# Double-buffering the split context operand in the closing slots, and reordering the output projection around the feed-forward work

A Trainium2 kernel in raw Bass, reviewed for correctness before it was run.

## The reference

~~~python
import numpy as np
import jax
import jax.numpy as jnp
def _softmax(x, axis=-1):
    return jax.nn.softmax(x, axis=axis)
def _gelu(x):
    return jax.nn.gelu(x, approximate=True)
def _silu(x):
    return jax.nn.silu(x)
def _sigmoid(x):
    return jax.nn.sigmoid(x)
def _layernorm(x, axis=-1, eps=1e-05):
    m = jnp.mean(x, axis=axis, keepdims=True)
    v = jnp.var(x, axis=axis, keepdims=True)
    return (x - m) / jnp.sqrt(v + eps)
def _scatter_add(tgt, idx, src, axis=0):
    return tgt.at[idx].add(src)
def _segment_sum(src, seg, n):
    return jax.ops.segment_sum(src, seg, n)
kernel_name = 'mk_sandwich_d1_jaxref_r4_5beb32'
def setup_inputs(seed: int=0):
    np.random.seed(seed)
    _w = jnp.asarray
    def _L0_attn_setup():
        import jax, jax.numpy as jnp
        import numpy as np
        B, S, D = (2, 512, 256)
        H, P = (16, 64)
        NUM_OUT = 256
        key = jax.random.key(seed)
        ks = jax.random.split(key, 9)
        sc = 0.05
        return {'x': jax.random.normal(ks[0], (B, S, D), jnp.float32), 'q_w': jax.random.normal(ks[1], (H, P, D), jnp.float32) * sc, 'q_b': jax.random.normal(ks[2], (H, 1, P), jnp.float32) * sc, 'k_w': jax.random.normal(ks[3], (H, P, D), jnp.float32) * sc, 'k_b': jax.random.normal(ks[4], (H, 1, P), jnp.float32) * sc, 'v_w': jax.random.normal(ks[5], (H, P, D), jnp.float32) * sc, 'v_b': jax.random.normal(ks[6], (H, 1, P), jnp.float32) * sc, 'l_w': jax.random.normal(ks[7], (NUM_OUT, P * H), jnp.float32) * sc, 'l_b': jax.random.normal(ks[8], (1, NUM_OUT), jnp.float32) * sc}
    _L0_attn_in = _L0_attn_setup()
    def _L0_ffn_setup():
        import jax, jax.numpy as jnp
        import numpy as np
        DIM = 256
        def _reference_tuple_inner(x, W_r, W_k, W_v, mu_r, mu_k):
            B, T, C = x.shape
            x_prev = jnp.concatenate([jnp.zeros((B, 1, C), x.dtype), x[:, :-1, :]], axis=1)
            xr = mu_r * x + (1.0 - mu_r) * x_prev
            xk = mu_k * x + (1.0 - mu_k) * x_prev
            r = jax.nn.sigmoid(jnp.einsum('btc,dc->btd', xr, W_r))
            k = jnp.einsum('btc,dc->btd', xk, W_k)
            k_act = jnp.square(jax.nn.relu(k))
            out = r * jnp.einsum('btc,dc->btd', k_act, W_v)
            new_state = x[:, -1, :]
            return (out, new_state)
        key = jax.random.key(seed)
        ks = jax.random.split(key, 6)
        B, T, C = (8, 512, DIM)
        x = jax.random.normal(ks[0], (B, T, C), dtype=jnp.float32)
        s = 1.0 / np.sqrt(C)
        W_r = jax.random.uniform(ks[1], (C, C), jnp.float32, -s, s)
        W_k = jax.random.uniform(ks[2], (C, C), jnp.float32, -s, s)
        W_v = jax.random.uniform(ks[3], (C, C), jnp.float32, -s, s)
        mu_r = jax.random.uniform(ks[4], (C,), jnp.float32)
        mu_k = jax.random.uniform(ks[5], (C,), jnp.float32)
        return {'x': x, 'W_r': W_r, 'W_k': W_k, 'W_v': W_v, 'mu_r': mu_r, 'mu_k': mu_k}
    _L0_ffn_in = _L0_ffn_setup()
    _d = {'L0_attn_x': _L0_attn_in['x'], 'L0_attn_q_w': _L0_attn_in['q_w'], 'L0_attn_q_b': _L0_attn_in['q_b'], 'L0_attn_k_w': _L0_attn_in['k_w'], 'L0_attn_k_b': _L0_attn_in['k_b'], 'L0_attn_v_w': _L0_attn_in['v_w'], 'L0_attn_v_b': _L0_attn_in['v_b'], 'L0_attn_l_w': _L0_attn_in['l_w'], 'L0_attn_l_b': _L0_attn_in['l_b'], 'L0_ffn_W_r': _L0_ffn_in['W_r'], 'L0_ffn_W_k': _L0_ffn_in['W_k'], 'L0_ffn_W_v': _L0_ffn_in['W_v'], 'L0_ffn_mu_r': _L0_ffn_in['mu_r'], 'L0_ffn_mu_k': _L0_ffn_in['mu_k']}
    _x0 = _d['L0_attn_x']
    _d['L0_attn_x'] = jax.random.normal(jax.random.fold_in(jax.random.key(seed), 1), (8, 1024, 256), dtype=_x0.dtype)
    del _x0
    return _d
def reference(L0_attn_x, L0_attn_q_w, L0_attn_q_b, L0_attn_k_w, L0_attn_k_b, L0_attn_v_w, L0_attn_v_b, L0_attn_l_w, L0_attn_l_b, L0_ffn_W_r, L0_ffn_W_k, L0_ffn_W_v, L0_ffn_mu_r, L0_ffn_mu_k):
    def _L0_attn_ref(x, q_w, q_b, k_w, k_b, v_w, v_b, l_w, l_b):
        import jax, jax.numpy as jnp
        import numpy as np
        B, S, D = (2, 512, 256)
        H, P = (16, 64)
        NUM_OUT = 256
        q = jnp.einsum('bsd,hpd->bhsp', x, q_w) + q_b
        k = jnp.einsum('bsd,hpd->bhsp', x, k_w) + k_b
        v = jnp.einsum('bsd,hpd->bhsp', x, v_w) + v_b
        scores = jnp.einsum('bhqp,bhkp->bhqk', q, k) / jnp.sqrt(jnp.float32(P))
        attn = jax.nn.softmax(scores, axis=2)
        ctx = jnp.einsum('bhqk,bhkp->bqhp', attn, v)
        concat = ctx.reshape(ctx.shape[0], ctx.shape[1], H * P)
        out = concat @ l_w.T + l_b
        return out
    def _L0_ffn_ref(x, W_r, W_k, W_v, mu_r, mu_k):
        import jax, jax.numpy as jnp
        import numpy as np
        DIM = 256
        def _reference_tuple_inner(x, W_r, W_k, W_v, mu_r, mu_k):
            B, T, C = x.shape
            x_prev = jnp.concatenate([jnp.zeros((B, 1, C), x.dtype), x[:, :-1, :]], axis=1)
            xr = mu_r * x + (1.0 - mu_r) * x_prev
            xk = mu_k * x + (1.0 - mu_k) * x_prev
            r = jax.nn.sigmoid(jnp.einsum('btc,dc->btd', xr, W_r))
            k = jnp.einsum('btc,dc->btd', xk, W_k)
            k_act = jnp.square(jax.nn.relu(k))
            out = r * jnp.einsum('btc,dc->btd', k_act, W_v)
            new_state = x[:, -1, :]
            return (out, new_state)
        return _reference_tuple_inner(x, W_r, W_k, W_v, mu_r, mu_k)[0]
    x = L0_attn_x
    x = x + _layernorm(_L0_attn_ref(_layernorm(x, axis=-1), L0_attn_q_w, L0_attn_q_b, L0_attn_k_w, L0_attn_k_b, L0_attn_v_w, L0_attn_v_b, L0_attn_l_w, L0_attn_l_b), axis=-1)
    x = x + _layernorm(_L0_ffn_ref(_layernorm(x, axis=-1), L0_ffn_W_r, L0_ffn_W_k, L0_ffn_W_v, L0_ffn_mu_r, L0_ffn_mu_k), axis=-1)
    return x
_drawn_inputs = setup_inputs
def setup_inputs(seed=0):
    import zlib
    import numpy as np
    out = dict(_drawn_inputs(seed))
    spreads = {}
    factors = {}
    for name, (base, spread) in spreads.items():
        noise = np.random.default_rng([zlib.crc32(name.encode()), seed]).standard_normal(out[name].shape)
        drawn = base * np.exp(spread * noise) if base else spread * noise
        out[name] = jnp.asarray(drawn.astype(out[name].dtype))
    for name, factor in factors.items():
        out[name] = (out[name] * factor).astype(out[name].dtype)
    return out
~~~

## The kernel before

This version passed the check below.

Parts that the change does not touch are left out, as marked.

~~~python
from contextlib import ExitStack
import concourse.bass as bass
from concourse import mybir
F32 = mybir.dt.float32
F32R = mybir.dt.float32r
ALU = mybir.AluOpType
ACT = mybir.ActivationFunctionType
AX = mybir.AxisListType
P = 128
HALF = 512
EPS = 1e-5
def attention_ffn_block(nc, x, wqk, bqk, wv, vb, wl, lb, ffn, mu, out, v_scr, c_scr):
    tokens, D = x.shape
    PAIRS = wqk.shape[0] - 1
    HP = PAIRS * P
    Dh = P // 2
    S = 1024
    B = tokens // S
    KT = S // P
    DC = D // P
    SLOTS = B * PAIRS
    assert PAIRS == 8 and KT == 8 and DC == 2 and S == 2 * HALF and B >= 3
# ... lines 23 to 26 left out
    with ExitStack() as ctx:
        def sb(name, shape, dt=F32):
            return ctx.enter_context(nc.sbuf_tensor(name, shape, dt))
        def sem(name):
            return ctx.enter_context(nc.semaphore(name))
# ... lines 32 to 75 left out
        score = [ctx.enter_context(nc.psum_tensor(f"score{h}", [P, S], F32)) for h in range(2)]
        context = ctx.enter_context(nc.psum_tensor("context", [P, S], F32))
        side = [ctx.enter_context(nc.psum_tensor(f"side{j}", [P, HALF], F32)) for j in range(2)]
# ... lines 79 to 102 left out
        IN = "stats mean norm high low v0 v1".split()
        POST = "bias stats mean norm x1 x1_stats x1_mean y".split()
        MIX = "diff mix high".split()
        TAIL = "square high gate product stats mean norm out".split()
        FF = "relu exp sum".split()
        AHEAD = {
            "pe": ((context_done, 2), (xn_transposed, 1), (v_done, 2), (qk_done, 4), (att_done, 1),
                   (y_transposed, 1), (ffr_done, 1), (ffv_done, 1)),
            "dve": ((in_step, len(IN)), (post_step, len(POST)), (mix_step, len(MIX)), (tail_step, 2 * len(TAIL))),
            "act": ((exp_done, 2), (xt_done, 1), (c_out_done, 1)),
            "pool": ((v_scaled_done, 8), (lo_done, 2), (w_lo_done, 1), (c_lo_done, 1), (ka_lo_done, 1)),
            "sp": ((v_out_dma, 16), (q_dma, 32), (c_out_dma, 16), (out_dma, 16)),
        }
        sp_passed, pool_passed, act_passed, dve_passed = sems("sp_passed pool_passed act_passed dve_passed")
        def exp_at(i, kt, h):
            return i * 16 + (kt * 2 + h + 3)
        def context_at(i, kt):
            return i * 8 + (kt + 3)
        def in_at(i, step):
            return i * len(IN) + (IN.index(step) + 1 + len(IN))
        def post_at(n, step):
            return n * len(POST) + (POST.index(step) + 1 + len(POST))
        def mix_at(n, step):
            return n * len(MIX) + (MIX.index(step) + 1 + len(MIX))
        def tail_at(n, step):
            return n * len(TAIL) + (TAIL.index(step) + 1 + 2 * len(TAIL))
        def ff_at(n, step):
            return n * len(FF) + (FF.index(step) + 1)
        def y_at(n, step):
            return n * 2 + step
        QK = (("k", 0), ("q", 0), ("q", 1), ("k", 1))
        def f_at(n, u):
            return n * 4 + (u + 1)
        def hi_at(n, u):
            return n * 4 + (u + 1)
        def lo_at(n, u):
            return n * 4 + (u + 3)
        def qk_at(n, u):
            return n * 4 + (u + 5)
        def v_at(i, c):
            return i * 2 + (c + 3)
        class Slot:
            def __init__(self, i, b, p, par, qk=True, pre=True, post=True, tail=True, more=True):
                self.i, self.b, self.p, self.par, self.more = i, b, p, par, more
                self.qk, self.pre, self.post, self.tail = qk, pre, post, tail
        def walk(fori, first_tiles, slot, last_slot):
            first_tiles()
            with fori(0, 4) as q:
                for par in range(2):
                    slot(Slot(q * 2 + par, 0, q * 2 + par, par, post=False, tail=False))
            slot(Slot(8, 1, 0, 0, tail=False))
            slot(Slot(9, 1, 1, 1))
            with fori(0, 3) as q:
# ... lines 156 to 162 left out
            with fori(0, 3) as q:
                for par in range(2):
                    slot(Slot(q * 2 + (first + par), B - 1, q * 2 + par, par, pre=False))
            slot(Slot(first + 6, B - 1, 6, 0, pre=False))
            slot(Slot(first + 7, B - 1, 7, 1, pre=False, qk=False, more=False))
            last_slot(first, first - 1, None, 1)
            with fori(0, 3) as q:
                for par in range(2):
                    last_slot(q * 2 + (first + 1 + par), q * 2 + (first + par), q * 2 + (first - 1 + par), par)
            last_slot(first + 7, first + 6, first + 5, 0, more=False)
            last_slot(None, SLOTS - 1, SLOTS - 2, 1)
            last_slot(None, None, SLOTS - 1, 0)
        def halves(c):
            return slice(c * HALF, (c + 1) * HALF)
        def head_rows(h):
            return slice(h * Dh, (h + 1) * Dh)
        raw = e_ring[:, :, :].rearrange("p a c -> p (a c)")
        raw_wl = raw[:, 0:2 * S].rearrange("p (g d) -> p g d", d=D)
        raw_ffn = raw[:, 2 * S:2 * S + 3 * DC * D].rearrange("p (w c) -> p w c", w=3)
        raw_x = raw[:, 2 * S:4 * S].rearrange("p (t d) -> p t d", d=D)
        def first_tile(t):
            return raw_x[:, t, :]
        def first_bank(t, c):
            return (context, score[1])[t % 2][:, halves(c)]
        def first_transposed(t):
            bank = side[t - 6][:, :] if t >= 6 else (score[0], score[1], context)[t // 2][:, halves(t % 2)]
            return bank[:, 0:D]
        SIDE0, SIDE1, LAST_K, LAST_R, LAST_Y = range(5)
        banks = [side[0][:, :], side[1][:, :], context[:, 0:HALF], context[:, HALF:S], score[0][:, 0:HALF]]
        OUT_PARTS = ((0, 2), (2, 5), (5, 8))
        block = ctx.enter_context(nc.Block())
        @block.sync
        def _(sp):
            for s, n in AHEAD["sp"]:
                sp.sem_inc(s, n)
            for g in range(2):
                sp.dma_start(first_tile(slice(4 * g, 4 * g + 4)),
                             x_tiles[4 * g:4 * g + 4].rearrange("n p d -> p n d")).then_inc(first_x_dma[g], 16)
            sp.dma_start(e_ring[:, 0:2, :], wv).then_inc(wv_dma, 16)
            sp.dma_start(v_bias[:, :], vb.partition_broadcast(P)).then_inc(bias_dma, 16)
            sp.dma_start(qk_bias[:, :, :], bqk).then_inc(bias_dma, 16)
            sp.dma_start(l_bias[:, :], lb.partition_broadcast(P)).then_inc(bias_dma, 16)
            sp.dma_start(mu_sb[:, :, :], mu).then_inc(bias_dma, 16)
            def load_x(i):
                sp.wait_ge(xn_transposed, i + 1)
                sp.sem_inc(sp_passed, 1)
                sp.dma_start(x_n[:, :], x_tiles[i + 8]).then_inc(x_in_dma, 16)
            def load_w(n, pair):
                sp.wait_ge(w_lo_done, n + 1)
                sp.sem_inc(sp_passed, 1)
                sp.dma_start(w_raw[:, :, :], wqk[pair]).then_inc(w_raw_dma, 16)
# ... lines 214 to 235 left out
            def load_context(n, stored):
                sp.wait_ge(c_lo_done, n + 1)
                sp.sem_inc(sp_passed, 1)
                sp.wait_ge(c_out_dma, stored)
                sp.sem_inc(sp_passed, 1)
                sp.dma_start(c_in[:, :, :], c_scr_tiles[n]).then_inc(c_in_dma, 16)
            def load_residual(n, par):
                sp.wait_ge(tail_step, tail_at(n - 2, "out"))
# ... lines 244 to 263 left out
            def slot(s):
# ... lines 265 to 272 left out
                if s.pre:
                    store_v(s.i, s.b + 1, s.p)
                    sp.wait_ge(v_out_dma, s.i * 16 + 32)
                    sp.sem_inc(sp_passed, 1)
                if s.more:
                    load_v(s.i + 1, 1 - s.par)
                if s.qk:
                    move_k(s.i + 1, 1 - s.par, 0)
                    move_q(s.i + 1, 1 - s.par)
            def last_slot(n, a, o, par, more=True):
                if n is not None and o is None:
                    load_context(n, 16 * SLOTS + 16)
                if n is not None and more:
                    load_context(n + 1, 16 * SLOTS + 16)
                if n is not None:
# ... lines 288 to 293 left out
        def _(pool):
# ... lines 295 to 304 left out
            pool.wait_ge(pool_ready, 2)
            def low(out, full, high):
                return pool.tensor_tensor(out, full, high.bitcast(F32), ALU.subtract)
            def power(row, sem_, at, done, n):
                pool.wait_ge(sem_, at)
                pool.sem_inc(pool_passed, 1)
                pool.tensor_tensor(var_eps[:, row:row + 1], mean_var[:, row, 1:2], eps[:, :], ALU.add).then_inc(done, 1)
# ... lines 312 to 315 left out
            def split_w(n):
# ... lines 317 to 319 left out
                pool.sem_inc(pool_passed, 1)
                low(w_lo[:, :, :], w_raw[:, :, :], w_hi[:, :, :]).then_inc(w_lo_done, 1)
            def split_qk(n, par, u):
                pool.wait_ge(hi_done, hi_at(n, u))
# ... lines 324 to 327 left out
                    pool.sem_inc(pool_passed, 1)
                for h, done in enumerate((lo_first, lo_done)):
                    rows = head_rows(h)
                    if kind == "q":
                        low(q_lo[rows, halves(c)], qk_f[rows, u % 2, :],
                            q_st[rows, par, h, halves(c)]).then_inc(done, 1)
                    else:
                        low(k_sw[rows, par, h, halves(c)], qk_f[rows, u % 2, :],
                            k_st[rows, par, h, halves(c)]).then_inc(done, 1)
                    pool.wait_ge(done, n * 4 + (u + 1) if h == 0 else lo_at(n, u))
                    pool.sem_inc(pool_passed, 1)
            def scale_v(s, kt):
                pool.wait_ge(inv_done, s.i * 8 + (kt + 1))
                pool.sem_inc(pool_passed, 1)
                if kt == 0:
                    pool.wait_ge(v_pair_dma, s.i * 16 + 16)
                    pool.sem_inc(pool_passed, 1)
                pool.tensor_tensor(v_scaled[:, kt % 2, :].rearrange("p (h c) -> p h c", h=2),
                                   v_pair[:, s.par, kt, :].rearrange("p (h c) -> p h c", h=2),
                                   e_inv[:, kt % 2, :].unsqueeze(2).broadcast_to([P, 2, Dh]),
                                   ALU.mult).then_inc(v_scaled_done, 1)
            def split_context(n):
                pool.wait_ge(c_hi_done, n + 1)
                pool.sem_inc(pool_passed, 1)
                pool.wait_ge(att_done, n + 1)
                pool.sem_inc(pool_passed, 1)
                low(c_lo[:, :, :], c_in[:, :, :], c_hi[:, :, :]).then_inc(c_lo_done, 1)
            def split_ka(n):
                pool.wait_ge(tail_step, tail_at(n, "high"))
                pool.sem_inc(pool_passed, 1)
                low(ka_lo[:, :, :], k_sq[:, :, :], ka_hi[:, :, :]).then_inc(ka_lo_done, 1)
            def split_mix(n):
                pool.wait_ge(mix_step, mix_at(n, "high"))
                pool.sem_inc(pool_passed, 1)
                low(mix_lo[:, :, :, :], mix[:, :, :, :], mix_hi[:, :, :, :]).then_inc(mix_lo_done, 1)
            def first_tiles():
                for g in range(2):
                    tiles = slice(4 * g, 4 * g + 4)
                    pool.wait_ge(first_moments, 4 * g + 4)
                    pool.tensor_tensor(first_eps[:, tiles].unsqueeze(2), first_mean[:, tiles, 1:2],
                                       eps[:, :].unsqueeze(1).broadcast_to([P, 4, 1]),
                                       ALU.add).then_inc(first_power, 1)
                    pool.wait_ge(first_power, 2 * g + 1)
                    pool.tensor_tensor(first_rstd[:, tiles], first_eps[:, tiles], neg_half[:, :].broadcast_to([P, 4]),
                                       ALU.pow).then_inc(first_power, 1)
                split_w(0)
                for u in range(3):
                    split_qk(0, 0, u)
# ... lines 376 to 383 left out
            def slot(s):
                n, o = s.i - 8, s.i - 9
                for kt in range(KT):
# ... lines 387 to 395 left out
                    if kt == 2 and s.qk:
                        split_w(s.i + 1)
                    if kt == 2 and s.post:
                        split_context(n)
                    if kt == 3 and s.tail:
                        split_mix(o)
                    if kt == 5 and s.tail:
                        split_ka(o)
                    if 3 <= kt <= 5 and s.qk:
                        split_qk(s.i + 1, 1 - s.par, kt - 3)
                    if kt == 6 and s.tail:
                        power_ff(o)
            def last_slot(n, a, o, par, more=True):
                if n is not None and o is None:
                    split_context(n)
                if a is not None:
                    power_att(a)
                if o is not None:
                    split_ka(o)
                if a is not None:
                    power_x1(a)
                if o is not None:
                    power_ff(o)
                if a is not None:
                    split_mix(a)
                if n is not None and more:
                    split_context(n + 1)
            walk(pool.Fori, first_tiles, slot, last_slot)
        @block.scalar
        def _(act):
            for s, n in AHEAD["act"]:
                act.sem_inc(s, n)
            act.wait_ge(bias_dma, 64)
            act.activation(qk_bias[:, 0, :], qk_bias[:, 0, :], ACT.Copy, scale=Dh ** -0.5).then_inc(bias_ready, 1)
            act.wait_ge(bias_ready, 1)
            def high_w(n):
                act.wait_ge(w_raw_dma, n * 16 + 16)
                act.wait_ge(qk_done, qk_at(n - 1, 3))
                act.activation(w_hi[:, :, :], w_raw[:, :, :], ACT.Copy).then_inc(w_hi_done, 1)
            def keep_xt(i, buf, t):
                act.wait_ge(in_step, in_at(i, "low"))
                act.sem_inc(act_passed, 1)
                for dst, src in ((xt_hi, xn_hi), (xt_lo, xn_lo)):
                    last = act.activation(dst[:, buf, :, bass.ts(t, P)], src[:, :, :].bitcast(F32), ACT.Copy)
                last.then_inc(xt_done, 1)
            def full_qk(n, pair, u):
                act.wait_ge(qk_done, qk_at(n, u))
                act.wait_ge(lo_done, lo_at(n, u - 2))
                act.sem_inc(act_passed, 1)
                act.activation(qk_f[:, u % 2, :], side[1][:, :], ACT.Identity,
                               bias=qk_bias[:, "qk".index(QK[u][0]), bass.ds(pair, 1)],
                               scale=Dh ** -0.5 if QK[u][0] == "q" else 1.0).then_inc(f_done, 1)
            def high_qk(n, par, u):
                kind, c = QK[u]
                act.wait_ge(f_done, f_at(n, u))
                for h in range(2):
                    last = act.activation((q_st if kind == "q" else k_st)[head_rows(h), par, h, halves(c)],
                                          qk_f[head_rows(h), u % 2, :], ACT.Copy)
                last.then_inc(hi_done, 1)
            def exps(i, kt):
                for h in range(2):
# ... lines 457 to 466 left out
            def ff_gate(n, bank):
# ... lines 468 to 470 left out
                act.wait_ge(ff_step, ff_at(n, "exp"))
                act.activation(gate[:, :], gate[:, :], ACT.Copy, bias=1.0).then_inc(ff_step, 1)
            def keep_y(n, t, bank):
                act.wait_ge(mix_step, mix_at(n - 1, "mix"))
                act.sem_inc(act_passed, 1)
                act.activation(y_t[:, :, 0:1], y_t[:, :, P:P + 1], ACT.Copy,
                               scale=not_first[:, bass.ds(t, 1)]).then_inc(y_step, 1)
                act.wait_ge(y_transposed, n + 2)
                act.wait_ge(y_step, y_at(n, 1))
                act.activation(y_t[:, :, 1:P + 1], banks[bank][:, 0:D].rearrange("p (c t) -> p c t", c=DC),
                               ACT.Copy).then_inc(y_step, 1)
            def keep_context(i):
                act.wait_ge(context_done, context_at(i, 7))
                act.wait_ge(c_out_dma, i * 16 + 16)
                act.activation(c_out[:, :], context[:, :], ACT.Copy).then_inc(c_out_done, 1)
            def store_context(i, b, p):
                act.wait_ge(c_out_done, i + 2)
# ... lines 488 to 492 left out
            def first_tiles():
                high_w(0)
                for t in range(KT):
                    act.wait_ge(first_t, t + 1)
                    act.activation(xt_hi[:, 0, :, bass.ts(t, P)],
                                   first_transposed(t).rearrange("p (c t) -> p c t", c=DC),
                                   ACT.Copy).then_inc(first_high, 1)
                act.wait_ge(wv_dma, 16)
                act.activation(wv_hi[:, :, :], e_ring[:, 0:2, :], ACT.Copy).then_inc(wv_high, 1)
                for u in range(3):
                    full_qk(0, 0, u)
                    high_qk(0, 0, u)
                act.wait_ge(wl_dma, 16)
                act.activation(wl_hi[:, :, :], raw_wl, ACT.Copy).then_inc(weights_high, 1)
                act.wait_ge(ffn_dma, 16)
                act.activation(ffn_hi[:, :, :, :].rearrange("p w c d -> p w (c d)"), raw_ffn,
                               ACT.Copy).then_inc(weights_high, 1)
                act.wait_ge(weights_split, 1)
                for d in first_v_dma:
                    act.wait_ge(d, 16 * KT // 2)
                exps(0, 0)
            def slot(s):
                n, o = s.i - 8, s.i - 9
                for kt in range(KT):
# ... lines 517 to 519 left out
                    if kt == 2 and s.tail:
                        keep_y(o, s.p, SIDE0)
                    if kt == 4 and s.tail:
                        ff_relu(o, SIDE0)
                    if kt == 5 and s.tail:
                        ff_gate(o, SIDE0)
                    if 3 <= kt <= 5 and s.qk:
                        full_qk(s.i + 1, s.p + 1, kt - 3)
                        high_qk(s.i + 1, 1 - s.par, kt - 3)
                    if kt < KT - 1:
                        exps(s.i, kt + 1)
                    elif s.more:
                        exps(s.i + 1, 0)
                    if kt == 1 and s.pre:
                        keep_xt(s.i, (s.b + 1) % 2, s.p)
                    if kt == 1 and s.qk:
                        high_w(s.i + 1)
                keep_context(s.i)
                store_context(s.i, s.b, s.p)
                if s.tail:
                    store_out(o)
            def high_context(n):
                act.wait_ge(c_in_dma, n * 16 + 16)
                act.wait_ge(att_done, n + 1)
                act.activation(c_hi[:, :, :], c_in[:, :, :], ACT.Copy).then_inc(c_hi_done, 1)
            def last_slot(n, a, o, par, more=True):
                if n is not None and o is None:
                    high_context(n)
                if o is not None:
                    ff_relu(o, LAST_K)
                    ff_gate(o, LAST_R)
                if n is not None and more:
                    high_context(n + 1)
                if a is not None:
                    keep_y(a, a - (SLOTS - 9), LAST_Y)
                if o is not None:
                    store_out(o)
            walk(act.Fori, first_tiles, slot, last_slot)
        @block.vector
        def _(dve):
            for s, n in AHEAD["dve"]:
                dve.sem_inc(s, n)
            dve.memset(y_t[:, :, :], 0.0)
            def high(out, full):
                return dve.tensor_copy(out, full)
            def low(out, full, high_part):
                return dve.tensor_tensor(out, full, high_part.bitcast(F32), ALU.subtract)
            def moments(row, src, sem_, at_src, at_stats):
                if at_src is not None:
                    dve.wait_ge(sem_, at_src)
                dve.bn_stats(stats[:, row, :], src).then_inc(sem_, 1)
                dve.wait_ge(sem_, at_stats)
                dve.sem_inc(dve_passed, 1)
                dve.bn_aggr(mean_var[:, row, :], stats[:, row, :]).then_inc(sem_, 1)
            def normalise(out, src, row):
                return dve.tensor_scalar(out, src, mean_var[:, row, 0:1], rstd[:, row:row + 1],
                                         ALU.subtract, ALU.mult)
            def in_moments(i):
# ... lines 578 to 582 left out
            def in_split(i):
# ... lines 584 to 588 left out
                dve.wait_ge(in_step, in_at(i, "high"))
                low(xn_lo[:, :, :], xn, xn_hi[:, :, :]).then_inc(in_step, 1)
            def in_v(i, c):
                dve.wait_ge(v_done, v_at(i, c))
# ... lines 593 to 596 left out
            def maxima(i, kt):
                for h in range(2):
                    dve.wait_ge(scores_done, i * 16 + (kt * 2 + h + 1))
                    dve.reduce_max(neg_max[:, kt % 2, h:h + 1], score[h][:, :], AX.X,
                                   negate=True).then_inc(max_done, 1)
            def inverse(i, kt):
                dve.wait_ge(exp_done, exp_at(i, kt, 1))
                dve.reciprocal(e_inv[:, kt % 2, :], e_sum[:, kt % 2, :]).then_inc(inv_done, 1)
            def post_high_context(n):
                dve.wait_ge(c_in_dma, n * 16 + 16)
                dve.wait_ge(att_done, n + 1)
                high(c_hi[:, :, :], c_in[:, :, :]).then_inc(c_hi_done, 1)
            def post_attention(n):
                dve.wait_ge(att_done, n + 2)
                dve.wait_ge(y_transposed, n + 1)
                dve.tensor_tensor(att[:, :], side[0][:, 0:D], l_bias[:, :], ALU.add).then_inc(post_step, 1)
# ... lines 613 to 623 left out
            def post_mix(n):
# ... lines 625 to 629 left out
                for w in range(2):
                    for c in range(DC):
                        last = dve.scalar_tensor_tensor(mix[:, w, c, :], mix[:, 1, c, :], mu_sb[:, w, c:c + 1],
                                                        y_t[:, c, 0:P], ALU.mult, ALU.add)
                last.then_inc(mix_step, 1)
                dve.wait_ge(mix_step, mix_at(n, "mix"))
                high(mix_hi[:, :, :, :], mix[:, :, :, :]).then_inc(mix_step, 1)
# ... lines 637 to 656 left out
            def first_tiles():
# ... lines 658 to 670 left out
                for t in range(KT):
                    dve.wait_ge(first_high, t + 1)
                    low(xt_lo[:, 0, :, bass.ts(t, P)], first_transposed(t).rearrange("p (c t) -> p c t", c=DC),
                        xt_hi[:, 0, :, bass.ts(t, P)]).then_inc(first_low, 1)
                dve.wait_ge(wv_high, 1)
                low(wv_lo[:, :, :], e_ring[:, 0:2, :], wv_hi[:, :, :]).then_inc(wv_split, 1)
                dve.wait_ge(bias_dma, 64)
                for t in range(KT):
# ... lines 679 to 692 left out
            def slot(s):
                n, o = s.i - 8, s.i - 9
                for kt in range(KT):
# ... lines 696 to 726 left out
                    if kt == 5 and s.tail:
                        tail_gate(o)
            def last_slot(n, a, o, par, more=True):
                if a is not None:
                    post_attention(a)
# ... lines 732 to 747 left out
        def _(pe):
# ... lines 749 to 751 left out
            def take(bank, *freed):
                for done, at in busy[bank]:
                    pe.wait_ge(done, at)
                busy[bank] = list(freed)
            def split_product(out, pairs, first=True, last=True):
                terms = [t for a_hi, a_lo, b_hi, b_lo in pairs
                         for t in ((a_hi, b_hi), (a_hi, b_lo), (a_lo, b_hi))]
                for k, (a, b) in enumerate(terms):
                    mm = pe.matmul(out, a, b, start=first and k == 0, stop=last and k == len(terms) - 1)
                return mm
            def transpose_xn(i):
                take(0, (in_step, in_at(i, "low")))
                pe.wait_ge(in_step, in_at(i, "norm"))
                for c in range(DC):
                    mm = pe.transpose(side[0][:, bass.ts(c, P)], x_n[:, bass.ts(c, P)], ident[:, :])
                mm.then_inc(xn_transposed, 1)
            def project_v(i, c):
                take(1 - c, (in_step, in_at(i, ("v0", "v1")[c])))
                pe.wait_ge(in_step, in_at(i, "low"))
                split_product(side[1 - c][:, :],
                              [(xn_hi[:, k, :], xn_lo[:, k, :], wv_hi[:, k, halves(c)], wv_lo[:, k, halves(c)])
                               for k in range(DC)]).then_inc(v_done, 1)
            def project_qk(n, u):
# ... lines 775 to 778 left out
                kind, half = QK[u]
                w = slice(0, P) if kind == "q" else slice(P, 2 * P)
                buf = (n // 8) % 2
                split_product(side[1][:, :],
                              [(w_hi[:, k, w], w_lo[:, k, w], xt_hi[:, buf, k, halves(half)],
                                xt_lo[:, buf, k, halves(half)]) for k in range(DC)]).then_inc(qk_done, 1)
            def scores(i, par, kt):
                if kt == 0:
                    pe.wait_ge(q_dma, i * 32 + 64)
                    pe.wait_ge(k_dma[0], i * 64 + 64)
                if kt == KT // 2:
                    pe.wait_ge(k_dma[1], i * 64 + 64)
                for h in range(2):
                    pe.wait_ge(exp_done, i * 16 + (kt * 2 + h + 1))
                    for c in range(2):
                        for k in (k_st, k_sw):
                            mm = pe.matmul(score[h][:, halves(c)], k[:, par, h, bass.ts(kt, P)],
                                           q_st[:, par, h, halves(c)], start=k is k_st, stop=k is k_sw)
                    mm.then_inc(scores_done, 1)
            def weighted(i, kt):
                if kt == 0:
                    pe.wait_ge(c_out_done, i + 1)
                pe.wait_ge(v_scaled_done, i * 8 + (kt + 9))
                for c in range(2):
                    for h in range(2):
                        mm = pe.matmul(context[head_rows(h), halves(c)], v_scaled[:, kt % 2, head_rows(h)],
                                       e_ring[:, (2 * kt + h) % 4, halves(c)], start=kt == 0, stop=kt == KT - 1)
                mm.then_inc(context_done, 1)
            def project_out(n, part):
                if part == 0:
                    take(SIDE0, (post_step, post_at(n, "bias")))
                    pe.wait_ge(c_lo_done, n + 2)
                mm = split_product(side[0][:, 0:D],
                                   [(c_hi[:, g, :], c_lo[:, g, :], wl_hi[:, g, :], wl_lo[:, g, :])
                                    for g in range(*OUT_PARTS[part])], first=part == 0, last=part == 2)
                if part == 2:
                    mm.then_inc(att_done, 1)
            def transpose_y(n, bank):
                take(bank, (y_step, y_at(n, 2)))
                pe.wait_ge(post_step, post_at(n, "y"))
                for c in range(DC):
                    mm = pe.transpose(banks[bank][:, bass.ts(c, P)], att[:, bass.ts(c, P)], ident[:, :])
                mm.then_inc(y_transposed, 1)
            def feed_k(n, bank):
                take(bank, (ff_step, ff_at(n, "relu")))
                pe.wait_ge(mix_lo_done, n + 1)
                for d in range(DC):
                    mm = split_product(banks[bank][:, bass.ts(d, P)],
                                       [(ffn_hi[:, 1, c, bass.ts(d, P)], ffn_lo[:, 1, c, bass.ts(d, P)],
                                         mix_hi[:, 1, c, :], mix_lo[:, 1, c, :]) for c in range(DC)])
# ... lines 829 to 840 left out
            def first_tiles():
# ... lines 842 to 852 left out
                for t in range(KT):
                    for c in range(2):
                        if t >= 2:
                            pe.wait_ge(first_out, 2 * (t - 2) + c + 1)
                        split_product(first_bank(t, c),
                                      [(xt_hi[:, 0, k, bass.ts(t, P)], xt_lo[:, 0, k, bass.ts(t, P)],
                                        wv_hi[:, k, halves(c)], wv_lo[:, k, halves(c)])
                                       for k in range(DC)]).then_inc(first_v, 1)
                pe.wait_ge(first_out, 2 * KT)
                scores(0, 0, 0)
            def slot(s):
                n, o = s.i - 8, s.i - 9
                busy[SIDE0] = [(post_step, post_at(o, "bias")) if s.tail else (in_step, in_at(s.i - 1, "v1"))]
                busy[SIDE1] = [(tail_step, tail_at(o - 1, "product")), (f_done, f_at(s.i, 2))][not s.tail:]
                for kt in range(KT):
                    if kt < KT - 1:
                        scores(s.i, s.par, kt + 1)
                    elif s.more:
                        scores(s.i + 1, 1 - s.par, 0)
                    weighted(s.i, kt)
                    if kt == 0:
                        project_qk(s.i, 3)
                    if kt == 0 and s.pre:
                        transpose_xn(s.i)
                    if kt == 1 and s.pre:
                        project_v(s.i, 0)
                    if kt == 1 and s.tail:
                        transpose_y(o, SIDE0)
                    if kt == 2 and s.pre:
                        project_v(s.i, 1)
                    if 2 <= kt <= 4 and s.qk:
                        project_qk(s.i + 1, kt - 2)
                    if kt == 3 and s.tail:
                        feed_k(o, SIDE0)
                    if kt == 4 and s.tail:
                        feed_r(o, SIDE0)
                    if kt == 5 and s.tail:
                        feed_v(o, SIDE1)
                    if kt >= 5 and s.post:
                        project_out(n, kt - 5)
            def last_slot(n, a, o, par, more=True):
                if n is not None:
                    busy[SIDE0] = [(post_step, post_at(a, "bias"))]
                if n is not None and o is None:
                    for part in range(3):
                        project_out(n, part)
                if o is not None:
                    busy[SIDE1] = [(tail_step, tail_at(o - 1, "product"))]
                    busy[LAST_K] = [(ff_step, ff_at(o - 1, "relu")), (c_out_done, SLOTS + 1)]
                    busy[LAST_R] = [(ff_step, ff_at(o - 1, "exp")), (c_out_done, SLOTS + 1)]
                    feed_k(o, LAST_K)
                    feed_r(o, LAST_R)
                if n is not None and o is not None:
                    for part in range(3):
                        project_out(n, part)
                if o is not None:
                    feed_v(o, SIDE1)
                if a is not None:
                    busy[LAST_Y] = [(y_step, y_at(a - 1, 2)), (exp_done, exp_at(SLOTS - 1, KT - 1, 1))]
                    transpose_y(a, LAST_Y)
            walk(pe.Fori, first_tiles, slot, last_slot)
def kernel(**inputs):
    import numpy as np
    import concourse.bacc as bacc
    from concourse.bass_utils import run_bass_kernel_spmd as run
    f = {k.replace("L0_", ""): np.asarray(v) for k, v in inputs.items()}
    x = f["attn_x"]
    B, S, D = x.shape
    H, Dh, _ = f["attn_q_w"].shape
    pairs, chunks = H * Dh // P, D // P
    def chunked(w):
        return w.T.reshape(chunks, P, -1).transpose(1, 0, 2)
    def by_pair(w):
        return chunked(w.reshape(H * Dh, D)).reshape(P, chunks, pairs, P).transpose(2, 0, 1, 3)
    wqk = np.concatenate([by_pair(f["attn_q_w"]), by_pair(f["attn_k_w"])], axis=-1)
    bqk = np.stack([f["attn_q_b"].reshape(pairs, P).T, f["attn_k_b"].reshape(pairs, P).T], axis=1)
    laid = {
        "x": x.reshape(B * S, D),
        "wqk": np.concatenate([wqk, wqk[:1]]),
        "bqk": np.concatenate([bqk, bqk[:, :, :1]], axis=-1),
        "wv": chunked(f["attn_v_w"].reshape(H * Dh, D)),
        "vb": f["attn_v_b"].reshape(H * Dh),
# ... lines 935 to 939 left out
    laid = {k: np.ascontiguousarray(v) for k, v in laid.items()}
    nc = bacc.Bacc("TRN2", target_bir_lowering=False, num_devices=1)
    aps = {k: nc.dram_tensor(f"in_{k}", v.shape, F32, kind="ExternalInput").ap() for k, v in laid.items()}
    out = nc.dram_tensor("out", (B * S, D), F32, kind="ExternalOutput").ap()
    v_scr = nc.dram_tensor("v_scr", (B, pairs, P, S // P, P), F32, kind="Internal").ap()
    c_scr = nc.dram_tensor("c_scr", (B, S // P, P, pairs, P), F32, kind="Internal").ap()
    attention_ffn_block(nc, out=out, v_scr=v_scr, c_scr=c_scr, **aps)
    r = run(nc, [{f"in_{k}": v for k, v in laid.items()}], core_ids=[0])
    return r.results[0]["out"].reshape(B, S, D)
~~~

## The change

In the closing slots, where attention is finished and only output projection and feed-forward remain, the change gives the high and low parts of the context tile a second buffer. Odd tiles use the half of `xt_hi`/`xt_lo` that the last batch no longer needs, and even tiles keep `c_hi`/`c_lo`. ScalarE and GpSimd can then split tile n+1 while TensorE still projects tile n, so their waits on `att_done` move back by one. The third part of the output projection moves behind the transpose of y, so that the transpose no longer waits behind the whole projection.

~~~diff
--- before.py
+++ after.py
@@ -188,8 +188,12 @@
             bank = side[t - 6][:, :] if t >= 6 else (score[0], score[1], context)[t // 2][:, halves(t % 2)]
             return bank[:, 0:D]
         SIDE0, SIDE1, LAST_K, LAST_R, LAST_Y = range(5)
         banks = [side[0][:, :], side[1][:, :], context[:, 0:HALF], context[:, HALF:S], score[0][:, 0:HALF]]
+        def context_parts(odd):
+            if odd:
+                return [t[:, B % 2, 0, :].rearrange("p (g c) -> p g c", c=P) for t in (xt_hi, xt_lo)]
+            return c_hi[:, :, :], c_lo[:, :, :]
         OUT_PARTS = ((0, 2), (2, 5), (5, 8))
         block = ctx.enter_context(nc.Block())
         @block.sync
         def _(sp):
@@ -345,14 +349,15 @@
                 pool.tensor_tensor(v_scaled[:, kt % 2, :].rearrange("p (h c) -> p h c", h=2),
                                    v_pair[:, s.par, kt, :].rearrange("p (h c) -> p h c", h=2),
                                    e_inv[:, kt % 2, :].unsqueeze(2).broadcast_to([P, 2, Dh]),
                                    ALU.mult).then_inc(v_scaled_done, 1)
-            def split_context(n):
+            def split_context(n, last=False, odd=0):
+                c_hi, c_lo = context_parts(odd)
                 pool.wait_ge(c_hi_done, n + 1)
                 pool.sem_inc(pool_passed, 1)
-                pool.wait_ge(att_done, n + 1)
+                pool.wait_ge(att_done, n if last else n + 1)
                 pool.sem_inc(pool_passed, 1)
-                low(c_lo[:, :, :], c_in[:, :, :], c_hi[:, :, :]).then_inc(c_lo_done, 1)
+                low(c_lo, c_in[:, :, :], c_hi).then_inc(c_lo_done, 1)
             def split_ka(n):
                 pool.wait_ge(tail_step, tail_at(n, "high"))
                 pool.sem_inc(pool_passed, 1)
                 low(ka_lo[:, :, :], k_sq[:, :, :], ka_hi[:, :, :]).then_inc(ka_lo_done, 1)
@@ -413,14 +418,14 @@
                 if o is not None:
                     split_ka(o)
                 if a is not None:
                     power_x1(a)
+                if n is not None and more:
+                    split_context(n + 1, True, par)
                 if o is not None:
                     power_ff(o)
                 if a is not None:
                     split_mix(a)
-                if n is not None and more:
-                    split_context(n + 1)
             walk(pool.Fori, first_tiles, slot, last_slot)
         @block.scalar
         def _(act):
             for s, n in AHEAD["act"]:
@@ -537,20 +542,20 @@
                 keep_context(s.i)
                 store_context(s.i, s.b, s.p)
                 if s.tail:
                     store_out(o)
-            def high_context(n):
+            def high_context(n, at, odd):
                 act.wait_ge(c_in_dma, n * 16 + 16)
-                act.wait_ge(att_done, n + 1)
-                act.activation(c_hi[:, :, :], c_in[:, :, :], ACT.Copy).then_inc(c_hi_done, 1)
+                act.wait_ge(att_done, at)
+                act.activation(context_parts(odd)[0], c_in[:, :, :], ACT.Copy).then_inc(c_hi_done, 1)
             def last_slot(n, a, o, par, more=True):
                 if n is not None and o is None:
-                    high_context(n)
+                    high_context(n, n + 1, 0)
+                if n is not None and more:
+                    high_context(n + 1, n + 1, par)
                 if o is not None:
                     ff_relu(o, LAST_K)
                     ff_gate(o, LAST_R)
-                if n is not None and more:
-                    high_context(n + 1)
                 if a is not None:
                     keep_y(a, a - (SLOTS - 9), LAST_Y)
                 if o is not None:
                     store_out(o)
@@ -803,9 +808,10 @@
                     for h in range(2):
                         mm = pe.matmul(context[head_rows(h), halves(c)], v_scaled[:, kt % 2, head_rows(h)],
                                        e_ring[:, (2 * kt + h) % 4, halves(c)], start=kt == 0, stop=kt == KT - 1)
                 mm.then_inc(context_done, 1)
-            def project_out(n, part):
+            def project_out(n, part, odd=0):
+                c_hi, c_lo = context_parts(odd)
                 if part == 0:
                     take(SIDE0, (post_step, post_at(n, "bias")))
                     pe.wait_ge(c_lo_done, n + 2)
                 mm = split_product(side[0][:, 0:D],
@@ -892,25 +898,24 @@
                         project_out(n, kt - 5)
             def last_slot(n, a, o, par, more=True):
                 if n is not None:
                     busy[SIDE0] = [(post_step, post_at(a, "bias"))]
-                if n is not None and o is None:
-                    for part in range(3):
-                        project_out(n, part)
                 if o is not None:
                     busy[SIDE1] = [(tail_step, tail_at(o - 1, "product"))]
                     busy[LAST_K] = [(ff_step, ff_at(o - 1, "relu")), (c_out_done, SLOTS + 1)]
                     busy[LAST_R] = [(ff_step, ff_at(o - 1, "exp")), (c_out_done, SLOTS + 1)]
                     feed_k(o, LAST_K)
                     feed_r(o, LAST_R)
-                if n is not None and o is not None:
-                    for part in range(3):
-                        project_out(n, part)
+                if n is not None:
+                    for part in range(2):
+                        project_out(n, part, 1 - par)
                 if o is not None:
                     feed_v(o, SIDE1)
                 if a is not None:
                     busy[LAST_Y] = [(y_step, y_at(a - 1, 2)), (exp_done, exp_at(SLOTS - 1, KT - 1, 1))]
                     transpose_y(a, LAST_Y)
+                if n is not None:
+                    project_out(n, 2, 1 - par)
             walk(pe.Fori, first_tiles, slot, last_slot)
 def kernel(**inputs):
     import numpy as np
     import concourse.bacc as bacc
~~~

## The check

The check is the build for the chip, then a run in the instruction-level simulator with its race detector on. The run must end, and the outputs must be finite and agree with the reference within bounds. The ways it can end:

A. it passes
B. a data race: two accesses to the same memory (SBUF, PSUM or DRAM) that nothing orders, a PSUM bank conflict among them
C. a semaphore race: a wait that different increments can meet, or an increment or clear that is not ordered with a wait and can change what the wait sees
D. deadlock or hang: instructions wait on each other for ever, whether the build finds the cycle, the simulator stops, or the run times out
E. NaN or inf turns up in an output or on the way
F. wrong values: finite, but they differ from the reference by more than the check allows
G. a read of memory that was never written or still holds another tile's data, or an access out of bounds
H. the build refuses the kernel: no space, an operand or instruction that the hardware rules do not allow, or a check of the builder such as low-precision accumulation
I. the chip stops the program with an error

## The review, before the run

Constants: B = 8, SLOTS = 64. The closing calls run n = 56 (par 1), 57..62 (par 0,1,…), 63 (par 0), then two drain calls.

**Buffer choice (safe).** The producer uses `par` for tile n+1 and the consumer uses `1 - par` for tile n.
- n=56, par 1: project even, split 57 into odd.
- n=57, par 0: project odd, split 58 into even.
- n=62, par 1: split 63 into odd; n=63, par 0 projects odd.

The explicit `high_context(n, n + 1, 0)` and `split_context(n)` for 56 are even. The ordinary slots default to even on Pool and PE, matching the DVE's `c_hi`.

**Borrowed memory (safe).** `B % 2` is 0, and batch 7 reads `buf = (n // 8) % 2` = 1. `keep_xt` during batch 6 writes buffer 1, and batch 7 has `pre=False`. The last readers of buffer 0 are the projections of pairs 48..55. ScalarE passes their `qk_done` in `full_qk` long before it writes tile 57, and Pool inherits that order through `c_hi_done`. The view of 1024 columns as 8 × 128 matches `c_in`. Both xt tensors already serve as split matmul operands.

**Reuse (safe).** `att_done` starts at 1, so it reaches n+2 after `project_out(n)`. Tile n+1 overwrites the buffer of n-1, which needs `att_done >= n+1`. `high_context(n + 1, n + 1, par)` waits for exactly that. `split_context(n + 1, True, par)` waits for its own argument, also n+1. For tile 59 the value is 59, meaning projection 57 is done. ScalarE overwriting a high part that Pool still reads is closed too: each next load of `c_in` waits for `c_lo_done`.

**`c_in` (safe).** It is still single. `load_context(n+1)` waits for `c_lo_done >= n+2`, so split n has finished, and that split followed the ScalarE read of the same tile.

**Semaphore counts (safe).** `c_hi_done` passes from DVE to ScalarE at 56, ordered by `att_done >= 57`. `c_lo_done` and `att_done` can now run one ahead of a waiter. Each has one working engine incrementing in order, and every wait is `wait_ge`. `scores` waiting on `exp_done` per head already has this looseness.

**PSUM (safe).** The projection stays open in `side[0]` while `feed_v` writes `side[1]` and `transpose_y` writes `score[0]`. The Trainium skill's PSUM page confines a start flag's clear to its own bank, so the partial sum survives. DVE reads `side[0]` only after part 2 raises `att_done`, and part 0 still waits for the previous bias read.

**Deadlock (least trusted).** ScalarE now runs `high_context(n+1)` before `ff_relu(o)`, and Pool runs `split_context(n+1)` before `power_ff(o)`. Any dependence of load n+1 on the tail of o in the same call would close a cycle.

SP issues `load_context(n + 1, …)` before the block under `if n is not None:`. `load_residual(n)` waits for `tail_at(n - 2, "out")`, and n-2 is o. With argument n, that wait stalls only the next call's load, and tail o finishes in the current one. An argument of n+1 would hang, but the call is not shown. The guard lacks `more`, so n=63 would load tile 64, and tile 56 would be skipped. It must therefore be n.

The rest of the chain for call n:
- Load n+1 needs split n and tail n-3, both from the previous call.
- `high_context(n+1)` also needs projection n-1, the end of PE's previous call.
- `feed_v(o)` needs `split_ka(o)`, which Pool reaches before `split_context`.
- `transpose_y(a)` needs `power_att(a)` and `power_x1(a)`, also earlier on Pool.
- Part 2 waits for nothing new.

For n=56, split 56 comes first on Pool and releases load 57; no cycle forms.

**Numerics and build.** Products and accumulation order are unchanged. Register-valued waits keep their earlier form.

Chances: A 86, B 4, C 2, D 4, E 0.5, F 1.5, G 0.5, H 1, I 0.5.

Forecast: A

## The result

The version passed the check.

## An earlier try

An earlier version of this change failed with a data race:

~~~text
RaceCondition: Single-core race (core 0)
WRITE(c_hi) without proper synchronization with prior op READ(c_hi) which is PE instruction #11343, but this WRITE is only synchronized with PE instructions through #11341.
Prior Instruction I-11640 :  PE Matmult out=[dt.float32@side0_set:[[512, 128], [1, 256]]] in=[dt.float32r@wl_lo_set+1280:[[2048, 128], [1, 256]], dt.float32r@c_hi_set+640:[[1024, 128], [1, 128]]] start_tensor_calc=False stop_tensor_calc=False tile_size=(128, 128) tile_position=(0, 0) 
Current Instruction I-5263 : ACT Activation wait:S[att_done]>=56 out=[dt.float32r@c_hi_set:[[1024, 128], [1, 1024]]] in=[dt.float32@c_in_set:[[1024, 128], [1, 1024]], 0, 1, 0] func=ActivationFunctionType.Copy  update:S[c_hi_done]++1
~~~

From that version to this one:

~~~diff
--- before.py
+++ after.py
@@ -537,27 +537,27 @@
                         exps(s.i + 1, 0)
                     if kt == 1 and s.pre:
                         keep_xt(s.i, (s.b + 1) % 2, s.p)
                     if kt == 1 and s.qk:
                         high_w(s.i + 1)
                 keep_context(s.i)
                 store_context(s.i, s.b, s.p)
                 if s.tail:
                     store_out(o)
-            def high_context(n, odd):
+            def high_context(n, at, odd):
                 act.wait_ge(c_in_dma, n * 16 + 16)
-                act.wait_ge(att_done, n)
+                act.wait_ge(att_done, at)
                 act.activation(context_parts(odd)[0], c_in[:, :, :], ACT.Copy).then_inc(c_hi_done, 1)
             def last_slot(n, a, o, par, more=True):
                 if n is not None and o is None:
-                    high_context(n, 0)
+                    high_context(n, n + 1, 0)
                 if n is not None and more:
-                    high_context(n + 1, par)
+                    high_context(n + 1, n + 1, par)
                 if o is not None:
                     ff_relu(o, LAST_K)
                     ff_gate(o, LAST_R)
                 if a is not None:
                     keep_y(a, a - (SLOTS - 9), LAST_Y)
                 if o is not None:
                     store_out(o)
             walk(act.Fori, first_tiles, slot, last_slot)
         @block.vector
~~~

## Which parts matter

Each of these was run through the same check:

- the change without its part at lines 349 to 417 (from `def split_context(n):`) of the kernel before: deadlocked ("DeadlockException: Deadlock detected! / simulate(): machine quiescent with 36 timeline(s) still parked — deadlock: /   core 0 I-11706: parked on DeviceAcquire { device: Engine { engine: PE, component: WAIT_STAGE }, role: OTHER, parts: DeviceParts { mask: 65535, mode: 0 } }")
- the change without its part at lines 421 to 547 (from `if n is not None and more:`) of the kernel before: deadlocked ("DeadlockException: Deadlock detected! / simulate(): machine quiescent with 30 timeline(s) still parked — deadlock: /   core 0 I-11695: parked on DeviceAcquire { device: Engine { engine: PE, component: WAIT_STAGE }, role: OTHER, parts: DeviceParts { mask: 65535, mode: 0 } }")

## Why

The change shortens the `att_done` waits of ScalarE and Pool, gives the split context a second buffer and reorders the closing work on PE, ScalarE and Pool. Each needs its own reason to hold.

**The first closing tile, 56.** `att_done` starts at 1, so it reaches k+2 once `project_out(k)` has finished. Tile 55 belongs to the last ordinary slot (`n, o = s.i - 8, s.i - 9` with `s.i` = 63) and uses `c_hi`, because `odd=0` is the default. Tile 56 also uses `c_hi`: `high_context(n, n + 1, 0)`. These two neighbouring tiles share a buffer, so the alternation has not begun, and the write must wait for projection 55, which is `att_done` 57.

The earlier try waited on `n`, and the race report prints `wait:S[att_done]>=56`. Value 56 covers projections no further than 54. The PE read it names is `c_hi_set+640`, which is g = 5, the first chunk of the last `OUT_PARTS` range. ScalarE could overwrite `c_hi` while that part still read it. The present `at` argument restores 57 there and leaves n+1 for the later tiles. Pool's `split_context(n)` for tile 56 already waited for 57 through `last=False`.

**The later tiles.** From the call for n = 57 on, tile n+1 goes into the buffer of n-1; tile 57, split in the call for 56, is the first tile in the borrowed memory. `high_context(n + 1, n + 1, par)` waits for `att_done` n+1, so projection n-1 is finished. That projection had itself waited for `c_lo_done`, so Pool's reads of the older high part are finished too. Pool applies the same bound with `n if last else n + 1`. PE reads tile n with `1 - par`. From tile 57 on that is the parity under which it was written one call earlier; for tile 56 it is 0, as in `high_context(n, n + 1, 0)` of the same call.

**Borrowed memory.** `B % 2` is 0. Batch 7 projects from buffer 1, and buffer 0 was last read for pairs 48 to 55.

**No cycle.** ScalarE now runs `high_context(n+1)` before `ff_relu(o)`. In PE's call, parts 0 and 1 of projection n come before `feed_v(o)`, and part 2 comes after it. The shortened bound needs only part 2 of the previous call, which is earlier in PE's order. With the old rule the wait would be n+2. ScalarE would then stand before `ff_relu(o)` waiting for part 2, while PE stood at `feed_v(o)`, which needs what the relu feeds. This is by reading and not run, and the body of `feed_v` is left out. `transpose_y(a)` may precede part 2 because it needs `att_done` a+2 = n+1, again from the previous call.

**The open sum.** Part 2 resumes the sum in `side[0]` after matmuls and transposes into other banks. `first=part == 0` keeps a second start out of it.

**What the runs with a part left out show.** By the line numbers, leaving out 349 to 417 removes the new Pool call while the old one stays deleted, so tiles 57 onward get no low part. Leaving out 421 to 547 likewise removes ScalarE's new call while the deletion of the old one stands; it also keeps Pool's old call beside the new one. A missing producer is enough to explain each deadlock. They do not test the shortened waits, the placement or the buffer choice.

The pass and the race decide the bound at tile 56. The remaining places rest on the single pass of the whole version and on reading. No run shows whether the reorder saves time.

## On a chip

The pass leaves open whether the reordering is faster on a chip; nothing shown measures it. In the closing slots, as already in the ordinary ones, the projection now stays open in `side[0]` while PE starts groups in other banks. The Trainium skill's page "PSUM — Partial Sum Buffer" reports that on trn2 a start clears bits only in its own bank, and that the chip raises no error when one group's start clears the bits of another open group.

## The review in hindsight

The forecast was right. What decided it was turning `att_done` into finished projections ("it reaches n+2 after `project_out(n)`") and checking that the writes of the later tiles wait for the previous reader of the same buffer. The deadlock trace was also sound, and it said openly that SP's lines were not shown.

There is one real gap. The reuse paragraph states the rule as "Tile n+1 overwrites the buffer of n-1", which does not hold for tile 56: it overwrites the buffer of tile 55. The number that closes this case, `att_done >= 57`, appears only under semaphore counts, as the order between DVE's and ScalarE's increments of `c_hi_done`. It was not presented as protection of `c_hi` against projection 55. That boundary is where the earlier try raced, so it deserved a line of its own.

## What to carry to other kernels

When a single buffer becomes two, list the buffer of every tile across the boundary between the old phase and the new. Two neighbours there may still share a buffer, and that pair needs the old, longer wait. Convert each wait value into the last finished reader with real numbers: the race report's `wait:S[att_done]>=56` reaches projection 54, not 55. When a run with a part left out deadlocks, first see whether the part held a producer's only call: such a run does not test the waits.
